# A change to a kernel

A Trainium2 kernel in raw Bass. Each change is traced through the code before it is run; then its result is given, and at the end why.

## The inputs

From the reference program:

~~~python
kernel_name = 'mk_prb_d1_jaxref_r4_e74d09'
~~~

The reference program's inputs, by name, type and shape:

~~~text
L0_attn_x: float32 [4, 2048, 256]
L0_attn_Wq: float32 [256, 256]
L0_attn_bq: float32 [256]
L0_attn_Wk: float32 [256, 256]
L0_attn_bk: float32 [256]
L0_attn_Wv: float32 [256, 256]
L0_attn_bv: float32 [256]
L0_attn_Wo: float32 [256, 256]
L0_attn_bo: float32 [256]
L0_ffn_k0: bool [512, 1024]
L0_ffn_k1: bool [1024, 1024]
L0_ffn_k2: bool [1024, 256]
L0_ffn_s0: float32 []
L0_ffn_s1: float32 []
L0_ffn_s2: float32 []
~~~

## The kernel

This version passes the check below. Parts that the changes do not touch are left out, as marked.

~~~python
from contextlib import ExitStack
import numpy as np
import concourse.bass as bass
from concourse import mybir
ALU = mybir.AluOpType
ACT = mybir.ActivationFunctionType
AX = mybir.AxisListType
F32 = mybir.dt.float32
F32R = mybir.dt.float32r
BF16 = mybir.dt.bfloat16
U8 = mybir.dt.uint8
I32 = mybir.dt.int32
P = 128
B, N, D, H = 4, 2048, 256, 16
DH = D // H
T = B * N
G = B * H
F = 1024
C = 512
NC = T // C
CB = N // C
TT = C // P
DT = D // P
FT = F // P
KT = N // P
PARTS = 2
AUG = 3 * DH
ROWS = AUG + PARTS
EPS = 1e-5
ADDED = 2
SCALE = 1.0 / float(np.sqrt(np.float32(D)))
SAFE = 40.0
THETA = 10000.0
HEADS = 4
PASSES = G // HEADS
STEPS = HEADS * KT
PBUF = 4
BANKS = 3
FFN_FROM = 2
PIECES = 4
ACT_TURN = 25
SPLIT_AT = 44
SUMS = 2 * FT
GROUPS = SUMS + TT
def turns(with_projection):
    tasks = [(n, m, 1.0) for n in range(FT) for m in range(2 * DT)]
    if with_projection:
        tasks += [(GROUPS + t, m, 2.0) for t in range(TT) for m in range(DT)]
    tasks += [(FT + n, m, 1.0) for n in range(FT) for m in range(2 * FT)]
    tasks += [(SUMS + t, m, 0.5) for t in range(TT) for m in range(2 * FT)]
    size = {n: max(m for k, m, _ in tasks if k == n) + 1 for n, _, _ in tasks}
    rate = sum(cost for _, _, cost in tasks) / STEPS
    by_step, ends, spent, at = [], [], 0.0, 0
    for s in range(STEPS + FFN_FROM):
        turn = []
        while at < len(tasks) and (spent < rate * (s + 1 - FFN_FROM) - 1e-6 or s == STEPS + FFN_FROM - 1):
            turn.append(tasks[at][:2])
            spent += tasks[at][2]
            at += 1
        by_step.append(turn)
        ends.append([n for n, m in turn if m == size[n] - 1])
    order = [n for end in ends for n in end]
    return by_step, ends, {n: k for k, n in enumerate(order)}
TURNS, ENDS, ORDER = zip(*(turns(p) for p in (False, True)))
def groups_before(i, projects):
    return (GROUPS + TT) * i - CB * TT if projects else GROUPS * i
def ahead(b, r, n):
    return (b, r + n) if r + n < CB else (b + 1, r + n - CB)
def exists(last_batch, r, n):
    return not last_batch or r + n < CB
def prepare(nc, a, w, scratch):
    ctx = ExitStack()
    with ctx:
        def sb(name, shape, dt):
            return ctx.enter_context(nc.sbuf_tensor(name, shape, dt))
        def sem(name):
            return ctx.enter_context(nc.semaphore(name))
# ... lines 78 to 111 left out
        size = sb("size", [P, 3], F32)
# ... lines 113 to 124 left out
        ps_t = ctx.enter_context(nc.psum_tensor("ps_t", [P, DT, C], F32))
        ps_p = ctx.enter_context(nc.psum_tensor("ps_p", [P, 2, C], F32))
        ps_v = ctx.enter_context(nc.psum_tensor("ps_v", [P, TT, D], F32))
        ps_n = ctx.enter_context(nc.psum_tensor("ps_n", [P, 2, C], F32))
# ... lines 129 to 178 left out
        def _(sp):
# ... lines 180 to 182 left out
            for n, name in enumerate(("bq", "bk")):
                sp.dma_start(bqk[:, n], a[name].rearrange("(m p) -> p m", p=P), allow_slow_non_contiguous=True).then_inc(weights_loaded, 16)
            sp.dma_start(per_head_f[:], a["per_head"]).then_inc(weights_loaded, 16)
            sp.dma_start(wv[:], a["Wv"].rearrange("(k p) n -> p k n", p=P)).then_inc(weights_loaded, 16)
# ... lines 187 to 200 left out
            with sp.Fori(0, B) as b:
                for r in range(CB):
# ... lines 203 to 205 left out
                    for j in range(4):
# ... lines 207 to 210 left out
                        sp.wait_ge(parts_ready, 16 * b + (4 * r + j + 3))
                        sp.dma_start((q_out if j < DT else k_out)[b, j % DT, r], parts[:, j % 2].bitcast(F32)).then_inc(parts_stored[j % 2], 16)
            sp.wait_ge(fill_ready, 2)
            sp.dma_start(scratch["shift"][0], fill[:].bitcast(F32)).then_inc(fill_stored, 16)
# ... lines 215 to 220 left out
        def _(act):
            for u in range(2):
                act.dma_start(x_chunk[:, u], x_c[0, u]).then_inc(chunk_loaded[u], 16)
            def deviation(n, u):
                act.wait_ge(var_ready, n + 1)
                nc.scalar.activation(std[:, u], var[:, u], ACT.Sqrt, bias=eps[:, 0:1], scale=1.0 / D).then_inc(std_ready, 1)
            def normalise(b, r):
                u = r % 2
                act.wait_ge(ln_ready, 4 * b + (r + 1))
                act.wait_ge(xn_used, 4 * b + (r + 1))
                for t in range(TT):
                    last = nc.scalar.activation(xn[:, u, t], x_chunk[:, u, t], ACT.Identity,
                                                bias=shift_ln[:, u, t:t + 1], scale=rstd[:, u, t:t + 1])
                last.then_inc(xn_ready, 1)
            def load_x(b, r, then):
                u = r % 2
                act.wait_ge(xn_ready, 4 * b + (r + 1))
                act.dma_start(x_chunk[:, u], x_c[then[0], then[1]]).then_inc(chunk_loaded[u], 16)
            def transposed(b, r):
                u = r % 2
                act.wait_ge(xn_used, 4 * b + (r + 3))
                act.wait_ge(xnT_stored[u], 32 * b + 16 * (r // 2 + 1))
                nc.scalar.activation(xnT[:, u].rearrange("p k n -> p (k n)"), ps_t[:].rearrange("p k n -> p (k n)"),
                                     ACT.Copy).then_inc(xnT_ready, 1)
# ... lines 245 to 291 left out
            def turn(b, r):
                u = r % 2
                pe.wait_ge(xn_ready, 4 * b + (r + 1))
                for t in range(TT):
                    for k in range(DT):
                        last = nc.tensor.transpose(ps_t[:, k, t * P:(t + 1) * P], xn[:, u, t, k * P:(k + 1) * P], ident[:])
                last.then_inc(xn_used, 1)
# ... lines 299 to 356 left out
        def _(dve):
            steps = [0]
            def done(ins, on=None):
                steps[0] += 1
                ins.then_inc(bound_step, 1)
                dve.wait_ge(bound_step, steps[0])
# ... lines 363 to 386 left out
            def factors(bb, rr):
                u, n = rr % 2, 4 * bb + rr
                dve.wait_ge(std_ready, n + 1)
                nc.vector.reciprocal(rstd[:, u], std[:, u]).then_inc(rstd_done, 1)
                dve.wait_ge(rstd_done, n + 1)
                nc.vector.scalar_tensor_tensor(out=shift_ln[:, u], in0=mean2[:, u], scalar=-0.5, in1=rstd[:, u],
                                               op0=ALU.mult, op1=ALU.mult).then_inc(ln_ready, 1)
# ... lines 394 to 397 left out
            def swap(b, n):
                dve.wait_ge(qk_ready, 16 * b + (n + 1))
                dve.wait_ge(turn_done, 16 * b + (n + 7))
                dve.sem_inc(swap_begun, 1)
                nc.vector.stream_shuffle(swapped[:, n % 2], qk[:, n % 8], [i ^ 1 for i in range(32)]).then_inc(swap_done, 1)
            def keep_norms(b, r):
                dve.wait_ge(norm_done, 4 * b + (r + 2))
                dve.wait_ge(norm_used, 4 * b + (r + 2))
                nc.vector.tensor_tensor(norms[:], norms[:], ps_n[:, r % 2], ALU.max).then_inc(norm_used, 1)
            def split(b, n):
                x, p = turned[:, n % 2], parts[:, n % 2]
                if n % 4 == ADDED:
                    dve.wait_ge(turn_done, 16 * b + (n + 8))
                    dve.wait_ge(turn_step, 32 * b + (2 * n + 2))
                    dve.wait_ge(parts_ready, 16 * b + (n + 1))
                    nc.vector.tensor_tensor(x, by_cos[:, n % 2], swapped[:, n % 2], ALU.add).then_inc(turn_done, 1)
                dve.wait_ge(turn_done, 16 * b + (n + 9))
                dve.wait_ge(parts_stored[n % 2], 128 * b + 16 * (n // 2 + 1))
                nc.vector.tensor_copy(p[:, 0], x).then_inc(split_step, 1)
                dve.wait_ge(split_step, 16 * b + (n + 1))
                nc.vector.tensor_tensor(p[:, 1], x, p[:, 0].bitcast(F32), ALU.subtract).then_inc(parts_ready, 1)
            def bound_scores():
                dve.wait_ge(worst_turned, 1)
                done(nc.vector.tensor_copy(worst_row[:], ps_t[0:1, 0, 0:P]))
                done(nc.vector.tensor_tensor(prod[:], worst_row[:, 0:P // 2], worst_row[:, P // 2:P], ALU.mult))
                nc.vector.tensor_reduce(bound2[:], prod[:], AX.X, ALU.max).then_inc(bound2_ready, 1)
                dve.wait_ge(bound2_ready, 1)
                nc.vector.tensor_scalar(w["loose"][:], bound2[:], (SAFE / SCALE) ** 2, 0.0, ALU.is_le, ALU.is_equal).then_inc(fill_ready, 1)
            def spread_bound():
                dve.wait_ge(bound_spread, 1)
                done(nc.vector.tensor_scalar(bcol[:], ps_t[0:G, 1, 0:1], -1.0, None, ALU.mult))
                nc.vector.tensor_scalar(fill[:], zero[:].bitcast(F32), bcol[:, 0:1], None, ALU.add).then_inc(fill_ready, 1)
            def batch(b, last_batch):
                for r in range(CB):
# ... lines 432 to 441 left out
                    if not another:
                        keep_norms(b, r)
                        dve.wait_ge(norm_used, NC + 2)
                        nc.vector.tensor_reduce(worst[:], norms[:], AX.X, ALU.max).then_inc(worst_ready, 1)
                        split(b, n + 2)
                        bound_scores()
# ... lines 448 to 461 left out
            dve.wait_ge(ffn_loaded, 16 * 6)
            nc.vector.tensor_tensor(d0[:], k0[:, 0:DT], k0[:, DT:2 * DT], ALU.subtract).then_inc(d0_ready, 1)
            done(nc.vector.tensor_scalar(sign2[:], s_in[:], 0.0, 2.0, ALU.is_ge, ALU.mult))
            done(nc.vector.tensor_scalar(sign[:], sign2[:], -1.0, None, ALU.add))
# ... lines 466 to 468 left out
            done(nc.vector.tensor_tensor(w["scale"][:], scale01[:], s_in[:, 2:3], ALU.mult))
            nc.vector.tensor_scalar(sign_n[:], sign[:], -1.0, None, ALU.mult).then_inc(signs_ready, 1)
            with dve.Fori(0, B - 1) as b:
                batch(b, False)
            batch(B - 1, True)
def maxima(nc, w, scratch):
    ctx = ExitStack()
    with ctx:
        def sb(name, shape, dt):
            return ctx.enter_context(nc.sbuf_tensor(name, shape, dt))
        def sem(name):
            return ctx.enter_context(nc.semaphore(name))
# ... lines 481 to 484 left out
        ps = ctx.enter_context(nc.psum_tensor("ps_max", [P, 2, N], F32))
# ... lines 486 to 494 left out
        def _(sp):
            loose = sp.value_load(w["loose"][0:1, 0:1], min_val=0, max_val=1)
            with sp.If(loose > 0):
                with sp.Fori(0, G) as g:
                    sp.wait_ge(scores_ready, KT * g + KT)
                    k_head, q_head = heads_of(scratch)
                    sp.dma_start(k_rows[0:2 * DH, :].bitcast(F32), k_head[g]).then_inc(rows_loaded, 16)
# ... lines 502 to 505 left out
                    for n in range(PARTS):
                        sp.dma_start(shift_out[g, n], parts[:, n].bitcast(F32), allow_slow_non_contiguous=True).then_inc(shift_stored, 16)
                sp.wait_ge(shift_stored, 16 * PARTS * (G + 1))
        @block.tensor
        def _(pe):
            loose = pe.value_load(w["loose"][0:1, 0:1], min_val=0, max_val=1)
            with pe.If(loose > 0):
                pe.sem_inc(scores_ready, KT)
                with pe.Fori(0, G) as g:
                    pe.wait_ge(rows_loaded, 16 * 4 * g + 16 * 4)
                    for t in range(KT):
                        pe.wait_ge(scores_used, KT * g + (t + 1))
                        for c in range(CB):
                            last = nc.tensor.matmul(ps[:, t % 2, c * C:(c + 1) * C], q_rows[:, t * P:(t + 1) * P],
                                                    k_rows[:, c * C:(c + 1) * C], start=True, stop=True)
                        last.then_inc(scores_ready, 1)
                pe.wait_ge(scores_used, KT * G + 2)
        @block.vector
        def _(dve):
            loose = dve.value_load(w["loose"][0:1, 0:1], min_val=0, max_val=1)
            with dve.If(loose > 0):
                dve.sem_inc(scores_used, 2)
                dve.sem_inc(shift_stored, 16 * PARTS)
                with dve.Fori(0, G) as g:
                    for t in range(KT):
                        dve.wait_ge(scores_ready, KT * g + (KT + t + 1))
                        nc.vector.tensor_reduce(least[:, t:t + 1], ps[:, t % 2], AX.X, ALU.max, negate=True).then_inc(scores_used, 1)
                    dve.wait_ge(scores_used, KT * g + (KT + 2))
                    dve.wait_ge(shift_stored, 16 * PARTS * g + 16 * PARTS)
                    nc.vector.tensor_copy(parts[:, 0], least[:]).then_inc(split_step, 1)
                    dve.wait_ge(split_step, g + 1)
                    nc.vector.tensor_tensor(parts[:, 1], least[:], parts[:, 0].bitcast(F32), ALU.subtract).then_inc(shift_ready, 1)
GROUP_ROWS = P // 2
LOADS = 2 * (2 + 4)
def heads_of(scratch):
    return (scratch[name].rearrange("a (g d) n -> g a d n", d=DH) for name in ("k", "q"))
def load_rows(sp, scratch, g, q_rows, k_rows, loaded):
    k_head, q_head = heads_of(scratch)
    shift = scratch["shift"].rearrange("a g (h w n) -> g w a h n", w=2, n=C)
    q_half = scratch["q"].rearrange("a (g d) (h w n) -> g a w d h n", d=DH, w=2, n=C)
    for w in range(2):
        at = GROUP_ROWS * w
        sp.dma_start(k_rows[at:at + 2 * DH, :].bitcast(F32), k_head[g]).then_inc(loaded, 16)
        sp.dma_start(k_rows[at + 2 * DH:at + AUG, :].bitcast(F32), k_head[g, 0]).then_inc(loaded, 16)
        sp.dma_start(q_rows[at:at + DH].bitcast(F32), q_half[g, 0, w]).then_inc(loaded, 16)
        sp.dma_start(q_rows[at + DH:at + 2 * DH].bitcast(F32), q_half[g, 0, w]).then_inc(loaded, 16)
        sp.dma_start(q_rows[at + 2 * DH:at + AUG].bitcast(F32), q_half[g, 1, w]).then_inc(loaded, 16)
        sp.dma_start(q_rows[at + AUG:at + ROWS].bitcast(F32), shift[g, w]).then_inc(loaded, 16)
def attend(nc, a, w, scratch, out):
    ctx = ExitStack()
    with ctx:
        def sb(name, shape, dt):
            return ctx.enter_context(nc.sbuf_tensor(name, shape, dt))
        def sem(name):
            return ctx.enter_context(nc.semaphore(name))
# ... lines 561 to 566 left out
        xT = sb("xT", [P, DT, C], F32)
        xT_hi = sb("xT_hi", [P, DT, C], F32R)
        xT_lo = sb("xT_lo", [P, DT, C], F32R)
        h1_hi = sb("h1_hi", [P, FT, C], F32R)
        h1_lo = sb("h1_lo", [P, FT, C], F32R)
        h2_hi = sb("h2_hi", [P, FT, C], F32R)
        h2_lo = sb("h2_lo", [P, FT, C], F32R)
        rest = sb("rest_sum", [P, TT, D], F32)
        bo = sb("bo", [P, D], F32)
        wo = sb("wo", [P, DT, D], F32)
        bv = sb("bv", [P, DT], F32)
        headsT = sb("headsT", [P, DT, C], F32)
        y = sb("y", [P, TT, D], F32)
        bv_wide = y[:, 0].rearrange("p (k n) -> p k n", k=DT)
        last_headsT = probs[:, :, 0:DT * C].rearrange("p r (k n) -> p r k n", k=DT)
        last_y = probs[:, :, DT * C:DT * C + TT * D].rearrange("p r (t d) -> p r t d", t=TT)
        ps_s = ctx.enter_context(nc.psum_tensor("ps_s", [P, 2, 2, C], F32))
        ps_o = ctx.enter_context(nc.psum_tensor("ps_o", [P, C], F32))
        ps_f = ctx.enter_context(nc.psum_tensor("ps_f", [P, BANKS, C], F32))
        rows_loaded = [sem(f"rows_loaded{u}") for u in range(2)]
# ... lines 587 to 590 left out
        y_loaded = sem("y_loaded")
# ... lines 592 to 603 left out
        sums_spread = sem("sums_spread")
        sums_inverted = sem("sums_inverted")
        heads_ready = sem("heads_ready")
        heads_stored = [sem(f"heads_stored{u}") for u in range(2)]
        xT_high = sem("xT_high")
        xT_split = sem("xT_split")
        group_done = sem("group_done")
        high_ready = sem("high_ready")
        group_used = sem("group_used")
        rest_ready = sem("rest_ready")
        rest_stored = sem("rest_stored")
        y_stored = sem("y_stored")
        last_done = sem("last_done")
        last_ready = sem("last_ready")
# ... lines 618 to 626 left out
        def _(sp):
            def load_head(g, u):
                load_rows(sp, scratch, g, q_rows[:, u], k_rows[:, u], rows_loaded[u])
            def load_v(g, u):
                sp.dma_start(v_ones[:, u, :, 0:DH], v_src[g]).then_inc(v_loaded[u], 16)
            def store_head(i, j):
                u = j % 2
                sp.wait_ge(heads_ready, HEADS * i + (j + 1))
                for c in range(CB):
                    sp.dma_start(out_rows[HEADS * i + j, :, c * C:(c + 1) * C], heads[32 * c:32 * c + DH, u]).then_inc(heads_stored[u], 16)
            def one_pass(b, r, last):
                i = CB * b + r
                projects = not (type(b) is int and b == 0)
                sp.wait_ge(rest_stored, 16 * i + 16)
                sp.sem_inc(turn_begun, 1)
                sp.dma_start(rest[:], x_src[b, r]).then_inc(x_loaded, 16)
                if projects:
                    for u in range(2):
                        sp.wait_ge(heads_stored[u], 2 * 16 * CB * CB * b + 16 * CB)
                        sp.sem_inc(turn_begun, 1)
                    sp.wait_ge(y_stored, 16 * i - 16 * (CB - 1))
                    sp.sem_inc(turn_begun, 1)
                    sp.dma_start(headsT[:], heads_src[b - 1, r]).then_inc(y_loaded, 16)
                    sp.dma_start(y[:], rest_out[b - 1, r]).then_inc(y_loaded, 16)
                for j in range(HEADS):
                    u = j % 2
                    if not last or j < 2:
                        sp.wait_ge(scores_ready, 2 * STEPS * i + 2 * KT * (j + 1))
                        load_head(HEADS * i + (j + 2), u)
                        sp.wait_ge(pv_done, STEPS * i + (KT * (j + 1) + PBUF))
                        sp.sem_inc(turn_begun, 1)
                        load_v(HEADS * i + (j + 2), u)
                    if j == 1 and not last:
                        sp.wait_ge(xT_split, i + 1)
                        sp.sem_inc(turn_begun, 1)
                        sp.dma_start(xT[:], xT_src[b, r + 1] if r < CB - 1 else xT_src[b + 1, 0]).then_inc(xT_loaded, 16)
                    if j == 2 and projects:
                        sp.wait_ge(group_used, groups_before(i, True) + (ORDER[True][GROUPS + TT - 1] + 1 + BANKS))
                        sp.sem_inc(turn_begun, 1)
                        sp.dma_start(y_out[b - 1, r], y[:]).then_inc(y_stored, 16)
                    if j >= 1:
                        store_head(i, j - 1)
                sp.wait_ge(group_used, groups_before(i, projects) + (len(ORDER[projects]) + BANKS))
                sp.sem_inc(turn_begun, 1)
                sp.dma_start(rest_out[b, r], rest[:]).then_inc(rest_stored, 16)
                store_head(i, HEADS - 1)
            sp.wait_ge(rows_set, 1)
            load_head(0, 0)
            sp.dma_start(bo[:], a["bo"].rearrange("(o n) -> o n", o=1).broadcast_to([P, D])).then_inc(consts_loaded, 16)
            sp.dma_start(bv[:], a["bv"].rearrange("(k p) -> p k", p=P), allow_slow_non_contiguous=True).then_inc(consts_loaded, 16)
            sp.dma_start(wo[:], a["Wo"].rearrange("(k p) n -> p k n", p=P)).then_inc(consts_loaded, 16)
            load_v(0, 0)
            sp.dma_start(xT[:], xT_src[0, 0]).then_inc(xT_loaded, 16)
            load_head(1, 1)
            load_v(1, 1)
# ... lines 682 to 690 left out
            for r in range(CB):
                one_pass(B - 1, r, r == CB - 1)
            sp.wait_ge(rest_stored, 16 * (PASSES + 1))
            for u in range(2):
                sp.wait_ge(heads_stored[u], 16 * CB * (G // 2 + 1))
# ... lines 696 to 703 left out
        def _(act):
            def exponentials(i, s):
                for half in range(2):
                    act.wait_ge(scores_ready, 2 * STEPS * i + (2 * s + half + 1))
                    if half == 0:
                        act.wait_ge(pv_done, STEPS * i + (s + 1))
                    nc.scalar.activation(probs[:, s % PBUF, half * 2 * C:(half + 1) * 2 * C],
                                         ps_s[:, half].rearrange("p c n -> p (c n)"), ACT.Exp, scale=SCALE).then_inc(probs_ready, 1)
            for s in range(ACT_TURN):
                exponentials(0, s)
# ... lines 714 to 719 left out
        def _(pe):
            def scores(i, s, half):
                j, t = s // KT, s % KT
                u = j % 2
                if t == 0 and half == 0:
                    pe.wait_ge(rows_loaded[u], 16 * LOADS * 2 * i + 16 * LOADS * (j // 2 + 1))
                pe.wait_ge(probs_ready, 2 * STEPS * i + (2 * s + half + 1))
                for w in range(2):
                    rows = slice(GROUP_ROWS * w, GROUP_ROWS * w + ROWS)
                    last = nc.tensor.matmul(ps_s[:, half, w], k_rows[rows, u, t * P:(t + 1) * P],
                                            q_rows[rows, u, half], start=True, stop=True)
                last.then_inc(scores_ready, 1)
            def weigh(i, s):
                j, t = s // KT, s % KT
                u = j % 2
                if t == 0 and s == 0:
                    pe.wait_ge(ones_set, 1)
                if t == 0:
                    pe.wait_ge(v_loaded[u], 32 * i + 16 * (j // 2 + 1))
                    pe.wait_ge(raw_ready, HEADS * i + (j + 2))
                pe.wait_ge(probs_ready, 2 * STEPS * i + (2 * s + 4))
                for c in range(CB):
                    last = nc.tensor.matmul(ps_o[32 * c:32 * c + 2 * DH], v_ones[:, u, t], probs[:, s % PBUF, c * C:(c + 1) * C],
                                            start=(t == 0), stop=(t == KT - 1))
                last.then_inc(pv_done, 1)
            def beside(i, projects, n, m):
                k_th = ORDER[projects][n]
                before = groups_before(i, projects)
                bank = k_th % BANKS
                if m == 0:
                    pe.wait_ge(group_used, before + (k_th + 2 if k_th < BANKS - 1 else k_th + 1))
                    if n == 0:
                        pe.wait_ge(xT_split, i + 1)
                    if n == FT or n == SUMS:
                        pe.wait_ge(group_used, before + (ORDER[projects][n - 2] + 1 + BANKS))
                    if n == GROUPS:
                        pe.wait_ge(y_loaded, 32 * i - 32 * (CB - 1))
                if m == 2 * (FT - 1) and (n == FT or n == SUMS):
                    pe.wait_ge(group_used, before + (ORDER[projects][n - 1] + 1 + BANKS))
                if n < FT:
                    k, x, wt = m // 2, (xT_hi, xT_lo)[m % 2], w["w0"]
                    to, lhs, rhs, size = ps_f[:, bank], wt[:, k, n * P:(n + 1) * P], x[:, k], 2 * DT
                elif n < SUMS:
                    k, x, wt = m // 2, (h1_hi, h1_lo)[m % 2], w["w1"]
                    to, lhs, rhs, size = ps_f[:, bank], wt[:, k, (n - FT) * P:(n - FT + 1) * P], x[:, k], 2 * FT
                elif n < GROUPS:
                    k, x, t = m // 2, (h2_hi, h2_lo)[m % 2], n - SUMS
                    to, lhs, rhs, size = ps_f[:, bank, 0:D], x[:, k, t * P:(t + 1) * P], w["w2"][:, k], 2 * FT
                else:
                    t = n - GROUPS
                    to, lhs, rhs, size = ps_f[:, bank, 0:D], headsT[:, m, t * P:(t + 1) * P], wo[:, m], DT
                last = nc.tensor.matmul(to, lhs, rhs, start=(m == 0), stop=(m == size - 1))
                if m == size - 1:
                    last.then_inc(group_done, 1)
            def one_pass(i, projects, last=False):
                for s in range(FFN_FROM, STEPS + FFN_FROM, 2):
                    ahead_of = s < STEPS or not last
                    if ahead_of:
                        scores(i, s, 0)
                        scores(i, s, 1)
                    for n, m in TURNS[projects][s]:
                        beside(i, projects, n, m)
                    if ahead_of:
                        scores(i, s + 1, 0)
                    for n, m in TURNS[projects][s + 1]:
                        beside(i, projects, n, m)
                    if ahead_of:
                        scores(i, s + 1, 1)
                    weigh(i, s - 2)
                    weigh(i, s - 1)
            pe.sem_inc(pv_done, PBUF)
            for s in range(FFN_FROM):
                for half in range(2):
                    scores(0, s, half)
            pe.wait_ge(consts_loaded, 48)
            pe.wait_ge(bv_spread, 1)
            for k in range(DT):
                last = nc.tensor.matmul(ps_f[:, 0, 0:D], bv_wide[:, k], wo[:, k], start=(k == 0), stop=(k == DT - 1))
            last.then_inc(bias_made, 1)
            with pe.Fori(0, CB) as i:
                one_pass(i, False)
            with pe.Fori(CB, PASSES - 1) as i:
                one_pass(i, True)
            one_pass(PASSES - 1, True, last=True)
            pe.wait_ge(group_used, groups_before(PASSES, True) + BANKS)
            pe.wait_ge(raw_ready, G + 2)
            for r in range(CB):
                pe.wait_ge(last_loaded[r], 32)
                for t in range(TT):
                    if r > 0:
                        pe.wait_ge(last_ready, TT * (r - 1) + t + 1)
# ... lines 811 to 815 left out
        def _(pool):
# ... lines 817 to 819 left out
            def one_pass(i):
                for j in range(HEADS):
                    u = j % 2
                    if j == 0:
                        pool.wait_ge(x_loaded, 16 * i + 16)
                        for t in range(TT):
                            add = nc.gpsimd.tensor_tensor(rest[:, t], rest[:, t], bo[:], ALU.add)
                        add.then_inc(rest_ready, 1)
                    pool.wait_ge(sums_inverted, PIECES * HEADS * i + PIECES * (j + 1))
                    nc.gpsimd.tensor_tensor(heads[:, u], heads[:, u], sums[:, u], ALU.mult).then_inc(heads_ready, 1)
            with pool.Fori(0, PASSES) as i:
                one_pass(i)
        @block.vector
        def _(dve):
            def finish(i, j):
                u = j % 2
                dve.wait_ge(heads_stored[u], 32 * CB * i + 16 * CB * (j // 2 + 1))
                dve.wait_ge(pv_done, STEPS * i + (KT * (j + 1) + PBUF))
                nc.vector.tensor_copy(heads[:, u], ps_o[:]).then_inc(raw_ready, 1)
                dve.wait_ge(raw_ready, HEADS * i + (j + 3))
                dve.sem_inc(tail_begun, 1)
                nc.vector.stream_shuffle(sums[:, u], heads[:, u], [DH] * 32).then_inc(sums_spread, 1)
            def invert(i, j, piece):
                at = sums[:, j % 2, piece * (C // PIECES):(piece + 1) * (C // PIECES)]
                dve.wait_ge(sums_spread, HEADS * i + (j + 1))
                nc.vector.reciprocal(at, at).then_inc(sums_inverted, 1)
            def take(i, projects, n):
                k_th = ORDER[projects][n]
                bank = k_th % BANKS
                dve.wait_ge(group_done, groups_before(i, projects) + (k_th + 1))
                if n < SUMS:
                    hi, lo = ((h1_hi, h1_lo), (h2_hi, h2_lo))[n // FT]
                    hi, lo = hi[:, n % FT], lo[:, n % FT]
                    nc.vector.tensor_scalar(hi, ps_f[:, bank], 0.0, None, ALU.max).then_inc(high_ready, 1)
                    dve.wait_ge(high_ready, SUMS * i + (n + 1))
                    nc.vector.scalar_tensor_tensor(out=lo, in0=ps_f[:, bank], scalar=0.0, in1=hi.bitcast(F32),
                                                   op0=ALU.max, op1=ALU.subtract).then_inc(group_used, 1)
                elif n < GROUPS:
                    t = n - SUMS
                    if t == 0:
                        dve.wait_ge(rest_ready, i + 1)
                    nc.vector.scalar_tensor_tensor(out=rest[:, t], in0=ps_f[:, bank, 0:D], scalar=w["scale"][:, 0:1], in1=rest[:, t],
                                                   op0=ALU.mult, op1=ALU.add).then_inc(group_used, 1)
                else:
                    t = n - GROUPS
                    if t == 0:
                        dve.wait_ge(y_loaded, 32 * i - 32 * (CB - 1))
                    nc.vector.tensor_tensor(y[:, t], ps_f[:, bank, 0:D], y[:, t], ALU.add).then_inc(group_used, 1)
            def split(i):
                dve.wait_ge(xT_loaded, 16 * i + 16)
                nc.vector.tensor_copy(xT_hi[:], xT[:]).then_inc(xT_high, 1)
                dve.wait_ge(xT_high, i + 1)
                nc.vector.tensor_tensor(xT_lo[:], xT[:], xT_hi[:].bitcast(F32), ALU.subtract).then_inc(xT_split, 1)
            def one_pass(i, projects, last=False):
                for s in range(FFN_FROM, STEPS + FFN_FROM, 2):
                    for n in ENDS[projects][s] + ENDS[projects][s + 1]:
                        take(i, projects, n)
                    if s % KT == 0:
                        finish(i, s // KT - 1)
                    if s > KT and s % KT // 2 in range(1, PIECES + 1):
                        invert(i, s // KT - 1, s % KT // 2 - 1)
                    if s == SPLIT_AT and not last:
                        split(i + 1)
                for piece in range(PIECES):
                    invert(i, HEADS - 1, piece)
            nc.vector.memset(k_rows[:].bitcast(F32), 1.0).then_inc(rows_set, 1)
            dve.sem_inc(raw_ready, 2)
            dve.wait_ge(consts_loaded, 48)
# ... lines 888 to 891 left out
            dve.wait_ge(bias_made, 1)
            nc.vector.tensor_tensor(bo[:], bo[:], ps_f[:, 0, 0:D], ALU.add).then_inc(bias_ready, 1)
            dve.wait_ge(bias_ready, 1)
            dve.sem_inc(group_used, BANKS)
# ... lines 896 to 900 left out
            for r in range(CB):
                for t in range(TT):
                    bank = (ps_f[:, t] if t < BANKS else ps_o)[:, 0:D]
                    dve.wait_ge(last_done, TT * r + t + 1)
                    nc.vector.tensor_tensor(last_y[:, r, t], bank, last_y[:, r, t], ALU.add).then_inc(last_ready, 1)
def layer(nc, a, out):
    def dram(name, shape, dt):
        return nc.dram_tensor(name, shape, dt, kind="Internal").ap()
# ... lines 909 to 917 left out
    with ExitStack() as ctx:
        w = {
            "w0": ctx.enter_context(nc.sbuf_tensor("ffn_w0", [P, DT, F], F32R)),
            "w1": ctx.enter_context(nc.sbuf_tensor("ffn_w1", [P, FT, F], F32R)),
            "w2": ctx.enter_context(nc.sbuf_tensor("ffn_w2", [P, FT, D], F32R)),
            "scale": ctx.enter_context(nc.sbuf_tensor("ffn_scale", [P, 1], F32)),
            "loose": ctx.enter_context(nc.sbuf_tensor("loose", [1, 1], I32)),
# ... lines 925 to 928 left out
def tables():
    inv = np.float32(1.0) / np.float32(THETA) ** (np.arange(0, DH, 2, dtype=np.float32) / np.float32(DH))
    angle = np.arange(N, dtype=np.float32)[None, :] * np.repeat(inv.astype(np.float32), 2)[:, None]
    sign = np.where(np.arange(DH) % 2 == 0, np.float32(-1), np.float32(1))[:, None]
    cos = np.tile(np.cos(angle), (P // DH, 1)).astype(np.float32)
    sin = np.tile(np.sin(angle) * sign, (P // DH, 1)).astype(np.float32)
    same = (np.arange(P)[:, None] // DH == np.arange(32)[None, :] // (32 * DH // P)).astype(np.float32)
    return {"cos": cos, "sin": sin, "ident": np.eye(P, dtype=np.float32), "per_head": same}
INPUTS = {"x": "L0_attn_x", "Wq": "L0_attn_Wq", "bq": "L0_attn_bq", "Wk": "L0_attn_Wk", "bk": "L0_attn_bk", "Wv": "L0_attn_Wv",
          "bv": "L0_attn_bv", "Wo": "L0_attn_Wo", "bo": "L0_attn_bo", "k0": "L0_ffn_k0", "k1": "L0_ffn_k1", "k2": "L0_ffn_k2",
          "s0": "L0_ffn_s0", "s1": "L0_ffn_s1", "s2": "L0_ffn_s2"}
def kernel(**inputs):
# ... lines 941 to 951 left out
    for name, x in arrays.items():
        args[name[3:]] = nc.dram_tensor(name, x.shape, mybir.dt.from_np(x.dtype), kind="ExternalInput").ap()
    out = nc.dram_tensor("out_y", (B, N, D), F32, kind="ExternalOutput").ap()
# ... lines 955 to 958 left out
~~~

## The check

Each version is built for the chip and then run in the instruction-level simulator with its race detector on. The run must end, and the outputs must be finite and agree with the reference within bounds. A version can fail by a data race, a semaphore race, a deadlock, NaN or inf, wrong values, a read of memory that it has not written, or a refusal by the build. The simulator fills memory that was never written with NaN and refuses most reads of bytes that still belong to an earlier tile.

## Change 1, to the kernel above

~~~diff
--- before.py
+++ after.py
@@ -42,28 +42,52 @@
 SPLIT_AT = 44
 SUMS = 2 * FT
 GROUPS = SUMS + TT
-def turns(with_projection):
-    tasks = [(n, m, 1.0) for n in range(FT) for m in range(2 * DT)]
-    if with_projection:
-        tasks += [(GROUPS + t, m, 2.0) for t in range(TT) for m in range(DT)]
-    tasks += [(FT + n, m, 1.0) for n in range(FT) for m in range(2 * FT)]
-    tasks += [(SUMS + t, m, 0.5) for t in range(TT) for m in range(2 * FT)]
-    size = {n: max(m for k, m, _ in tasks if k == n) + 1 for n, _, _ in tasks}
-    rate = sum(cost for _, _, cost in tasks) / STEPS
-    by_step, ends, spent, at = [], [], 0.0, 0
-    for s in range(STEPS + FFN_FROM):
-        turn = []
-        while at < len(tasks) and (spent < rate * (s + 1 - FFN_FROM) - 1e-6 or s == STEPS + FFN_FROM - 1):
-            turn.append(tasks[at][:2])
-            spent += tasks[at][2]
-            at += 1
-        by_step.append(turn)
-        ends.append([n for n, m in turn if m == size[n] - 1])
-    order = [n for end in ends for n in end]
-    return by_step, ends, {n: k for k, n in enumerate(order)}
-TURNS, ENDS, ORDER = zip(*(turns(p) for p in (False, True)))
-def groups_before(i, projects):
-    return (GROUPS + TT) * i - CB * TT if projects else GROUPS * i
+FIRST, SECOND, THIRD = range(3)
+PROJECT_AT = 2 * 4
+ROUNDS = [(KT * j + t, n) for j in range(HEADS) for t, n in
+          [(3 * k + m, m + 1) for k in range(KT // 3) for m in range(2)] + [(KT - 1, 1)]]
+def sums_in(layer):
+    return (FT, FT, TT)[layer]
+def size_of(layer):
+    return (2 * DT, 2 * FT, 2 * FT)[layer]
+def spread(total, weights):
+    ends = [round(total * sum(weights[:n + 1]) / sum(weights)) for n in range(len(weights))]
+    return [e - b for b, e in zip([0] + ends, ends)]
+def visits():
+    weights = ([3, 4, 2] * (KT // 3) + [3]) * HEADS
+    counts = [[1, 2] * (FT // 2), [5] * 6 + [6] * 2, [3, 2, 3, 2]]
+    out, at = [], 0
+    for layer in (FIRST, SECOND, THIRD):
+        for phase, n in enumerate(counts[layer]):
+            share = [1, 0][:n] if layer == FIRST else weights[at:at + n]
+            part = 0
+            for count in spread(size_of(layer), share):
+                out.append([(layer, phase, part + m) for m in range(count)])
+                part += count
+            at += n
+    assert len(out) == len(weights)
+    return out
+def rounds():
+    left, out, ends = visits(), [], []
+    for at, (first, count) in enumerate(ROUNDS):
+        n = 3 if count == 2 else 1 if first % KT == KT - 1 else 0
+        out.append(left[:n])
+        ends.append([(layer, phase) for visit in left[:n] for layer, phase, part in visit if part == size_of(layer) - 1])
+        left = left[n:]
+    assert not left
+    return out, ends
+VISITS, ENDS = rounds()
+def place(projects, layer, phase):
+    if layer == FIRST:
+        return phase
+    return (FT + 1) * layer + phase + (TT if projects else 0)
+PROJECT_PLACE = FT + 1
+OUTS = (place(False, THIRD, TT) + 1, place(True, THIRD, TT) + 1)
+def swap_number(layer, phase):
+    return (FT - 1) * layer + phase
+SWAPS = swap_number(THIRD, TT - 1)
+def outs_before(i, projects):
+    return OUTS[True] * i - CB * TT if projects else OUTS[False] * i
 def ahead(b, r, n):
     return (b, r + n) if r + n < CB else (b + 1, r + n - CB)
 def exists(last_batch, r, n):
@@ -577,6 +601,7 @@
         bv = sb("bv", [P, DT], F32)
         headsT = sb("headsT", [P, DT, C], F32)
         y = sb("y", [P, TT, D], F32)
+        carry = (xT[:, 0], headsT[:, 0])
         bv_wide = y[:, 0].rearrange("p (k n) -> p k n", k=DT)
         last_headsT = probs[:, :, 0:DT * C].rearrange("p r (k n) -> p r k n", k=DT)
         last_y = probs[:, :, DT * C:DT * C + TT * D].rearrange("p r (t d) -> p r t d", t=TT)
@@ -607,7 +632,9 @@
         heads_stored = [sem(f"heads_stored{u}") for u in range(2)]
         xT_high = sem("xT_high")
         xT_split = sem("xT_split")
+        half_done = sem("half_done")
         group_done = sem("group_done")
+        carry_added = sem("carry_added")
         high_ready = sem("high_ready")
         group_used = sem("group_used")
         rest_ready = sem("rest_ready")
@@ -658,15 +685,16 @@
                         load_v(HEADS * i + (j + 2), u)
                     if j == 1 and not last:
                         sp.wait_ge(xT_split, i + 1)
+                        sp.wait_ge(group_used, outs_before(i, projects) + place(projects, FIRST, FT) + 1 + BANKS)
                         sp.sem_inc(turn_begun, 1)
                         sp.dma_start(xT[:], xT_src[b, r + 1] if r < CB - 1 else xT_src[b + 1, 0]).then_inc(xT_loaded, 16)
                     if j == 2 and projects:
-                        sp.wait_ge(group_used, groups_before(i, True) + (ORDER[True][GROUPS + TT - 1] + 1 + BANKS))
+                        sp.wait_ge(group_used, outs_before(i, True) + PROJECT_PLACE + TT + BANKS)
                         sp.sem_inc(turn_begun, 1)
                         sp.dma_start(y_out[b - 1, r], y[:]).then_inc(y_stored, 16)
                     if j >= 1:
                         store_head(i, j - 1)
-                sp.wait_ge(group_used, groups_before(i, projects) + (len(ORDER[projects]) + BANKS))
+                sp.wait_ge(group_used, outs_before(i, projects) + OUTS[projects] + BANKS)
                 sp.sem_inc(turn_begun, 1)
                 sp.dma_start(rest_out[b, r], rest[:]).then_inc(rest_stored, 16)
                 store_head(i, HEADS - 1)
@@ -742,55 +770,65 @@
                     last = nc.tensor.matmul(ps_o[32 * c:32 * c + 2 * DH], v_ones[:, u, t], probs[:, s % PBUF, c * C:(c + 1) * C],
                                             start=(t == 0), stop=(t == KT - 1))
                 last.then_inc(pv_done, 1)
-            def beside(i, projects, n, m):
-                k_th = ORDER[projects][n]
-                before = groups_before(i, projects)
-                bank = k_th % BANKS
-                if m == 0:
-                    pe.wait_ge(group_used, before + (k_th + 2 if k_th < BANKS - 1 else k_th + 1))
-                    if n == 0:
+            def out_used(i, projects, at):
+                pe.wait_ge(group_used, outs_before(i, projects) + max(at + 1, BANKS))
+            def beside(i, projects, layer, phase, part):
+                at = place(projects, layer, phase)
+                size = size_of(layer)
+                if part == 0:
+                    out_used(i, projects, at + 1)
+                    if layer == FIRST and phase == 0:
                         pe.wait_ge(xT_split, i + 1)
-                    if n == FT or n == SUMS:
-                        pe.wait_ge(group_used, before + (ORDER[projects][n - 2] + 1 + BANKS))
-                    if n == GROUPS:
-                        pe.wait_ge(y_loaded, 32 * i - 32 * (CB - 1))
-                if m == 2 * (FT - 1) and (n == FT or n == SUMS):
-                    pe.wait_ge(group_used, before + (ORDER[projects][n - 1] + 1 + BANKS))
-                if n < FT:
-                    k, x, wt = m // 2, (xT_hi, xT_lo)[m % 2], w["w0"]
-                    to, lhs, rhs, size = ps_f[:, bank], wt[:, k, n * P:(n + 1) * P], x[:, k], 2 * DT
-                elif n < SUMS:
-                    k, x, wt = m // 2, (h1_hi, h1_lo)[m % 2], w["w1"]
-                    to, lhs, rhs, size = ps_f[:, bank], wt[:, k, (n - FT) * P:(n - FT + 1) * P], x[:, k], 2 * FT
-                elif n < GROUPS:
-                    k, x, t = m // 2, (h2_hi, h2_lo)[m % 2], n - SUMS
-                    to, lhs, rhs, size = ps_f[:, bank, 0:D], x[:, k, t * P:(t + 1) * P], w["w2"][:, k], 2 * FT
-                else:
-                    t = n - GROUPS
-                    to, lhs, rhs, size = ps_f[:, bank, 0:D], headsT[:, m, t * P:(t + 1) * P], wo[:, m], DT
-                last = nc.tensor.matmul(to, lhs, rhs, start=(m == 0), stop=(m == size - 1))
-                if m == size - 1:
+                    if phase > 0:
+                        pe.wait_ge(half_done, SWAPS * i + swap_number(layer, phase))
+                if phase == 0 and layer > FIRST and part in (0, 2 * (FT - 2)):
+                    pe.wait_ge(group_used, outs_before(i, projects) + place(projects, layer - 1, FT if part else FT - 2) + 1 + BANKS)
+                k, low = part // 2, part % 2
+                for half in range(2):
+                    n = phase if half == 0 else (phase - 1) % sums_in(layer)
+                    rows = slice(GROUP_ROWS * half, GROUP_ROWS * (half + 1))
+                    bank = ps_f[:, (at + 1 - half) % BANKS]
+                    if layer == FIRST:
+                        to, lhs, rhs = bank, w0[rows, k, n * P:(n + 1) * P], (xT_hi, xT_lo)[low][rows, k]
+                    elif layer == SECOND:
+                        to, lhs, rhs = bank, w1[rows, k, n * P:(n + 1) * P], (h1_hi, h1_lo)[low][rows, k]
+                    else:
+                        to, lhs, rhs = bank[:, 0:D], (h2_hi, h2_lo)[low][rows, k, n * P:(n + 1) * P], w2[rows, k]
+                    begins = part == 0 and (half == 0 or phase == 0)
+                    ends = part == size - 1 and (half == 1 or phase == sums_in(layer) - 1)
+                    last = nc.tensor.matmul(to, lhs, rhs, start=begins, stop=ends)
+                    if ends:
+                        last.then_inc(group_done, 1)
+                    elif part == size - 1:
+                        last.then_inc(half_done, 1)
+            def project(i):
+                pe.wait_ge(y_loaded, 32 * i - 32 * (CB - 1))
+                for t in range(TT):
+                    at = PROJECT_PLACE + t
+                    out_used(i, True, at)
+                    for k in range(DT):
+                        last = nc.tensor.matmul(ps_f[:, at % BANKS, 0:D], headsT[:, k, t * P:(t + 1) * P], wo[:, k],
+                                                start=(k == 0), stop=(k == DT - 1))
                     last.then_inc(group_done, 1)
             def one_pass(i, projects, last=False):
-                for s in range(FFN_FROM, STEPS + FFN_FROM, 2):
-                    ahead_of = s < STEPS or not last
-                    if ahead_of:
-                        scores(i, s, 0)
-                        scores(i, s, 1)
-                    for n, m in TURNS[projects][s]:
-                        beside(i, projects, n, m)
-                    if ahead_of:
-                        scores(i, s + 1, 0)
-                    for n, m in TURNS[projects][s + 1]:
-                        beside(i, projects, n, m)
-                    if ahead_of:
-                        scores(i, s + 1, 1)
-                    weigh(i, s - 2)
-                    weigh(i, s - 1)
+                for n, (first, count) in enumerate(ROUNDS):
+                    more = first + FFN_FROM < STEPS or not last
+                    for m in range(2 * count):
+                        if more:
+                            scores(i, first + FFN_FROM + m // 2, m % 2)
+                        visit = m if count == 2 else m - 1
+                        if 0 <= visit < len(VISITS[n]):
+                            for layer, phase, part in VISITS[n][visit]:
+                                beside(i, projects, layer, phase, part)
+                    if projects and n == PROJECT_AT:
+                        project(i)
+                    for m in range(count):
+                        weigh(i, first + m)
+            w0, w1, w2 = w["w0"], w["w1"], w["w2"]
             pe.sem_inc(pv_done, PBUF)
             for s in range(FFN_FROM):
-                for half in range(2):
-                    scores(0, s, half)
+                scores(0, s, 0)
+                scores(0, s, 1)
             pe.wait_ge(consts_loaded, 48)
             pe.wait_ge(bv_spread, 1)
             for k in range(DT):
@@ -801,7 +839,7 @@
             with pe.Fori(CB, PASSES - 1) as i:
                 one_pass(i, True)
             one_pass(PASSES - 1, True, last=True)
-            pe.wait_ge(group_used, groups_before(PASSES, True) + BANKS)
+            pe.wait_ge(group_used, outs_before(PASSES, True) + BANKS)
             pe.wait_ge(raw_ready, G + 2)
             for r in range(CB):
                 pe.wait_ge(last_loaded[r], 32)
@@ -843,42 +881,67 @@
                 at = sums[:, j % 2, piece * (C // PIECES):(piece + 1) * (C // PIECES)]
                 dve.wait_ge(sums_spread, HEADS * i + (j + 1))
                 nc.vector.reciprocal(at, at).then_inc(sums_inverted, 1)
-            def take(i, projects, n):
-                k_th = ORDER[projects][n]
-                bank = k_th % BANKS
-                dve.wait_ge(group_done, groups_before(i, projects) + (k_th + 1))
-                if n < SUMS:
-                    hi, lo = ((h1_hi, h1_lo), (h2_hi, h2_lo))[n // FT]
-                    hi, lo = hi[:, n % FT], lo[:, n % FT]
-                    nc.vector.tensor_scalar(hi, ps_f[:, bank], 0.0, None, ALU.max).then_inc(high_ready, 1)
-                    dve.wait_ge(high_ready, SUMS * i + (n + 1))
-                    nc.vector.scalar_tensor_tensor(out=lo, in0=ps_f[:, bank], scalar=0.0, in1=hi.bitcast(F32),
-                                                   op0=ALU.max, op1=ALU.subtract).then_inc(group_used, 1)
-                elif n < GROUPS:
-                    t = n - SUMS
-                    if t == 0:
-                        dve.wait_ge(rest_ready, i + 1)
-                    nc.vector.scalar_tensor_tensor(out=rest[:, t], in0=ps_f[:, bank, 0:D], scalar=w["scale"][:, 0:1], in1=rest[:, t],
-                                                   op0=ALU.mult, op1=ALU.add).then_inc(group_used, 1)
+            def keep(i, projects, layer):
+                bank = ps_f[:, place(projects, layer, 0) % BANKS]
+                dve.wait_ge(group_done, outs_before(i, projects) + place(projects, layer, 0) + 1)
+                if layer == THIRD:
+                    dve.wait_ge(rest_ready, i + 1)
+                    add_rest(bank, TT - 1).then_inc(group_used, 1)
                 else:
-                    t = n - GROUPS
-                    if t == 0:
-                        dve.wait_ge(y_loaded, 32 * i - 32 * (CB - 1))
-                    nc.vector.tensor_tensor(y[:, t], ps_f[:, bank, 0:D], y[:, t], ALU.add).then_inc(group_used, 1)
+                    nc.vector.tensor_copy(carry[layer], bank).then_inc(group_used, 1)
+            def add_rest(bank, t):
+                return nc.vector.scalar_tensor_tensor(out=rest[:, t], in0=bank[:, 0:D], scalar=w["scale"][:, 0:1], in1=rest[:, t],
+                                                      op0=ALU.mult, op1=ALU.add)
+            def take(i, projects, layer, n):
+                final = n >= sums_in(layer) - 2
+                at = place(projects, layer, n + 1)
+                bank = ps_f[:, at % BANKS]
+                dve.wait_ge(group_done, outs_before(i, projects) + (place(projects, layer, sums_in(layer)) if final else at) + 1)
+                if layer == THIRD:
+                    if n == TT - 1:
+                        dve.wait_ge(group_used, outs_before(i, projects) + place(projects, layer, 0) + 1 + BANKS)
+                    add_rest(bank, n).then_inc(group_used, 1)
+                    return
+                if n == FT - 1:
+                    dve.wait_ge(group_used, outs_before(i, projects) + place(projects, layer, 0) + 1 + BANKS)
+                    nc.vector.tensor_tensor(carry[layer], bank, carry[layer], ALU.add).then_inc(carry_added, 1)
+                    dve.wait_ge(carry_added, 2 * i + layer + 1)
+                    bank = carry[layer]
+                hi, lo = ((h1_hi, h1_lo), (h2_hi, h2_lo))[layer]
+                hi, lo = hi[:, n], lo[:, n]
+                nc.vector.tensor_scalar(hi, bank, 0.0, None, ALU.max).then_inc(high_ready, 1)
+                dve.wait_ge(high_ready, SUMS * i + (FT * layer + n + 1))
+                nc.vector.scalar_tensor_tensor(out=lo, in0=bank, scalar=0.0, in1=hi.bitcast(F32),
+                                               op0=ALU.max, op1=ALU.subtract).then_inc(group_used, 1)
+            def take_projected(i):
+                dve.wait_ge(y_loaded, 32 * i - 32 * (CB - 1))
+                for t in range(TT):
+                    at = PROJECT_PLACE + t
+                    dve.wait_ge(group_done, outs_before(i, True) + at + 1)
+                    nc.vector.tensor_tensor(y[:, t], ps_f[:, at % BANKS, 0:D], y[:, t], ALU.add).then_inc(group_used, 1)
             def split(i):
                 dve.wait_ge(xT_loaded, 16 * i + 16)
                 nc.vector.tensor_copy(xT_hi[:], xT[:]).then_inc(xT_high, 1)
                 dve.wait_ge(xT_high, i + 1)
                 nc.vector.tensor_tensor(xT_lo[:], xT[:], xT_hi[:].bitcast(F32), ALU.subtract).then_inc(xT_split, 1)
             def one_pass(i, projects, last=False):
-                for s in range(FFN_FROM, STEPS + FFN_FROM, 2):
-                    for n in ENDS[projects][s] + ENDS[projects][s + 1]:
-                        take(i, projects, n)
-                    if s % KT == 0:
-                        finish(i, s // KT - 1)
-                    if s > KT and s % KT // 2 in range(1, PIECES + 1):
-                        invert(i, s // KT - 1, s % KT // 2 - 1)
-                    if s == SPLIT_AT and not last:
+                for n, (first, count) in enumerate(ROUNDS):
+                    j, ended = first // KT, first + count
+                    if ended % KT == 0:
+                        finish(i, j)
+                    for layer, phase in ENDS[n]:
+                        if phase == 0:
+                            keep(i, projects, layer)
+                        else:
+                            take(i, projects, layer, phase - 1)
+                        if phase == sums_in(layer) - 1:
+                            take(i, projects, layer, phase)
+                    if projects and n == PROJECT_AT:
+                        take_projected(i)
+                    piece = n % (len(ROUNDS) // HEADS)
+                    if j > 0 and piece < PIECES:
+                        invert(i, j - 1, piece)
+                    if first <= SPLIT_AT < ended and not last:
                         split(i + 1)
                 for piece in range(PIECES):
                     invert(i, HEADS - 1, piece)
~~~

### Trace

1. The diff, in order.
- Tables: `turns`/`groups_before` become `ROUNDS`, `VISITS`, `ENDS`, `place`, `OUTS`, `outs_before`, `SWAPS`.
- `carry = (xT[:, 0], headsT[:, 0])`: scratch aliases of two loaded buffers.
- New semaphores `half_done` and `carry_added`.
- SP: `xT` reload gains a `group_used` wait; the y and rest stores get new counts.
- PE: `beside` contracts 64 rows at a time, two row halves into two `ps_f` banks; `project` is separate; `one_pass` walks `ROUNDS`.
- PE tail wait uses `outs_before`.
- DVE: `keep`, `take`, `take_projected`, and `one_pass` by rounds.

2. Constants. KT=16, HEADS=4, STEPS=64, PASSES=16, FT=8, TT=4, DT=2, BANKS=3. Per head, `ROUNDS` gives (0,1),(1,2),(3,1),(4,2),(6,1),(7,2),(9,1),(10,2),(12,1),(13,2),(15,1): 11 rounds, 44 in all, covering 64 steps. Visits: 12 for FIRST, 6·5+2·6=42 for SECOND, 10 for THIRD, which is 64. The weights list also has 4·16=64, and rounds take 5·3+1=16 per head. Both asserts hold.

3. Places. FIRST takes 0..8; with projection, projections take 9..12, SECOND 13..21, THIRD 22..26. OUTS is (23, 27). `outs_before(4, True)` = 108−16 = 92 = 23·4, so the two loops join.

4. Do two row tiles meet in one bank? The Trainium skill's PSUM page says different row tiles must not write one bank at once. At place p, half 0 writes bank p+1 and half 1 bank p (mod 3), which are distinct. Half 1 of phase p+1 enters the bank that half 0 of phase p used; `pe.wait_ge(half_done, SWAPS * i + swap_number(layer, phase))` covers that. `half_done` gets 7+7+3=17 per pass, and SWAPS = 7·2+3 = 17. For SECOND phase 1 the wait is 17i+8: seven from FIRST and one from phase 0. Closed.

5. Is a bank overwritten before DVE has read it? `out_used(at+1)` needs before+max(at+2, 3), with 3 credits at the start. At at=5 that is before+7, so outs 0..3 are used; place 6 reuses the bank of place 3. At at=0 it is before+3: the whole previous pass is used, so the bank numbering restarting although 23 is not a multiple of 3 does no harm. DVE uses places in order: `keep` place 0, `take(n)` place n+1. In the last phase half 0 ends place 8 before half 1 ends place 7, and `final` makes both takes wait for both completions. Closed.

6. Accumulation flags. Output n starts with half 0 of phase n and ends with half 1 of phase n+1 in the same bank, with start False there. The wrapped output has half 1 in phase 0 and half 0 in the last phase as two separate groups, added through `carry` or through `rest`. The sums are complete.

7. Carry aliases. `keep` FIRST overwrites `xT[:, 0]` after its `group_done`, which follows PE's `xT_split` wait, so the split's reads are finished. The `xT` reload waits for place 8 to be used: before+9+3. `headsT[:, 0]` is overwritten after SECOND phase 0, whose `group_done` comes after those of the projections; the next headsT load follows `rest_stored` for the finished pass. `carry_added` reaches 2i+layer+1 in order. Closed.

8. h1 and h2 reads. Phase 0 part 0 of the next layer waits for place 6, so sums 0..5 are ready for k 0..5; part 12 waits for place 8, before k=6. Overwriting h1 in the next pass comes after DVE has waited for SECOND's ends. Closed.

9. Can PE and DVE block each other within a pass? FIRST finishes in round 7, `project` is at round 8, and DVE takes it at round 8. Round 3 starts phase 2, which needs out 0, kept in round 1. `finish` at rounds 10, 21, 32 and 43 waits for weighs ending that round, and PE's visits there need only outputs of earlier phases. No cycle found in middle rounds.

10. Scores ahead, an ordinary pass. Round (f,2) issues scores f+2 and f+3, then weighs f and f+1. Exponential f+2 needs `pv_done` of weigh f−2, already issued. At the end of a non-final pass, round (61,2) issues scores 63 and 64; step 64 is step 0 of the next pass, whose rows SP loads through `load_head(HEADS * i + (j + 2), u)`. That is sound.

11. The final pass, `one_pass(PASSES - 1, True, last=True)`. Does the guard stop at step 63? `more = first + FFN_FROM < STEPS or not last` is evaluated once per round, from the round's first step. The last rounds are (60,1), (61,2), (63,1).
- (60,1): 62 < 64, scores 62.
- (61,2): 63 < 64, so `more` is true; the loop runs m=0..3, and `first + FFN_FROM + m // 2` gives 63, 63, 64, 64.
- (63,1): 65, none.

The removed loop tested even s in pairs, so 64 and 65 were both skipped. The new grouping straddles the end, and `scores(15, 64, 0)` is issued.

12. What does that call wait for? j = 64//16 = 4, t = 0, u = 0, half = 0, so `pe.wait_ge(rows_loaded[u], 16 * LOADS * 2 * i + 16 * LOADS * (j // 2 + 1))` asks for 192·30 + 192·3 = 192·33 with LOADS=12. `load_rows` issues 2·6 DMAs of 16, 192 per head. Slot 0 receives even heads: 0 from the prologue, then two per pass. In the last pass `if not last or j < 2` admits only j=0 for slot 0, loading head 62. Heads 0, 2, …, 62 make 32 loads, or 192·32. The first use, `scores(0, 0, 0)`, waits for exactly 192, so the count has no initial credit.

13. Can anything supply the missing 192? Head 64 does not exist (G=64). The wait is unconditional on PE, and `weigh` 61..63 lie behind it in that queue. `finish(15, 3)` then waits for `pv_done` that never arrives, so `store_head` of the last head waits too. Some SP lines are left out, but the printed `load_head` and the final-pass call fix the number of loads.

14. Remaining places. The 64-row slices start at partitions 0 and 64 in both operands, legal row tiles; `w0` is bound before `one_pass` runs. `SPLIT_AT` 44 falls only in round (44,1). No earlier fault shows.

15. Forecast: the earlier passes run correctly, then the last pass's extra step 64 waits for a load count of 33 where only 32 can occur. This happens on every schedule, so PE never ends and the run hangs.

Verdict before the run: it deadlocks (chance of passing: 4 in 100).

### Result

The version deadlocked.

~~~text
DeadlockException: Deadlock detected!
simulate(): machine quiescent with 7 timeline(s) still parked — deadlock:
  The program has branches, so an instruction said to be still to come may never run.
  Core 0: PE is stuck at I-9635 (EventSemaphore, just before kernel.py:757): rows_loaded0 (Sem153) is 6144 and must be >= 6336. Everything found on this core that adds to it has run; SP I-4174 (DMACopy, kernel.py:577) is the last in program order.
  Core 0: ACT is stuck at I-10548 (EventSemaphore, just after kernel.py:738): barrier_Pool_Activation_PE_DVE_SP_release (Sem97) is 0 and must be >= 1. PL I-10557 (EventSemaphore) would add 4, but comes 6 instructions after I-9772, where PL is stuck.
  Core 0: DVE is stuck at I-10493 (TensorCopy, kernel.py:876): pv_done (Sem173) is 1025 and must be >= 1028. PE I-9659 (Matmult, kernel.py:770) would add 1, but comes 21 instructions after I-9635, where PE is stuck; 2 more instructions would add to it.
  Core 0: PL is stuck at I-9772 (TensorTensor, kernel.py:867): sums_inverted (Sem177) is 252 and must be >= 256. DVE I-10503 (Reciprocal, kernel.py:883) would add 1, but comes 6 instructions after I-10493, where DVE is stuck; 3 more instructions would add to it.
  Core 0: SP is stuck at I-4213 (EventSemaphore, just before kernel.py:699): group_used (Sem187) is 417 and must be >= 419. DVE I-10498 (TensorScalarPtr, kernel.py:893) would add 1, but comes 3 instructions after I-10493, where DVE is stuck; 1 more instruction would add to it.
~~~

## Trying a fix

Steps 11 to 13 hold the fault. PE waits for `rows_loaded0` at 6336 = 192·33 and has 6144 = 192·32. `pv_done` at 1025 against 1028 is `weigh` 61 to 63 missing. The repair must apply the end guard to each step inside a round.

~~~diff
--- before.py
+++ after.py
@@ -813,8 +813,8 @@
             def one_pass(i, projects, last=False):
                 for n, (first, count) in enumerate(ROUNDS):
-                    more = first + FFN_FROM < STEPS or not last
                     for m in range(2 * count):
-                        if more:
-                            scores(i, first + FFN_FROM + m // 2, m % 2)
+                        step = first + FFN_FROM + m // 2
+                        if step < STEPS or not last:
+                            scores(i, step, m % 2)
                         visit = m if count == 2 else m - 1
                         if 0 <= visit < len(VISITS[n]):
~~~

In the last pass round (61,2) now issues only the two halves of step 63, so PE reaches `weigh` 61 to 63 and `pv_done` can reach 1028. DVE then makes its last two takes, which bring `group_used` from 417 to 419, the count SP and the PE tail want. Other passes keep their instructions. The risk is a fault in the tail, hidden until now, or wrong values in the carried sums; both look unlikely from the counts. Chance of passing: 88 in 100.

The patched version passed the check.

The run confirms that leaving out step 64 in the last pass ends the deadlock, and that no hidden fault stops the tail or spoils the outputs in the simulator; the patched version was not run on a chip. The patch cures the fault. It adds no wait and gives up nothing of the change: rounds, row halves and carries stay. No other printed place needs mending; `first <= SPLIT_AT < ended` already covers every step of a round.

## Why change 1 failed

A wait for at least a count needs increments that can supply that count; the rule comes from the code and the message. The Trainium skill's page on debugging hangs lists unsatisfiable semaphore waits as a cause, so a chip would hang too (not run). Before the change, one test of `s < STEPS or not last` served two steps safely: s was even and so is `STEPS`, so a pair never straddled 64.

The trace in hindsight. The forecast was right. Step 11 decided it by running the last three rounds by hand, and step 12 by counting the loads. One consequence in step 13 is off: "so `store_head` of the last head waits too". SP is parked before that call, at `group_used`, where it needs 27·15 − 16 + 27 + 3 = 419, because two THIRD takes follow `finish` on DVE. The result settles step 13's doubt about left-out SP lines: everything found that adds to `rows_loaded0` had run. No second fault showed. The closures in steps 4 to 9 are supported by the patched version passing, in the simulator only.

To carry over. When a loop is regrouped into rounds, test a look-ahead guard for every step of a round, unless no round can straddle the end, and run the last rounds of the final pass by hand against the loads that pass still issues.
